# A change to a kernel

A Trainium2 kernel in raw Bass. Each change is traced through the code before it is run; then its result is given, and at the end why.

## The reference

~~~python
import numpy as np
import jax
import jax.numpy as jnp
def _softmax(x, axis=-1):
    return jax.nn.softmax(x, axis=axis)
def _gelu(x):
    return jax.nn.gelu(x, approximate=True)
def _silu(x):
    return jax.nn.silu(x)
def _sigmoid(x):
    return jax.nn.sigmoid(x)
def _layernorm(x, axis=-1, eps=1e-5):
    m = jnp.mean(x, axis=axis, keepdims=True)
    v = jnp.var(x, axis=axis, keepdims=True)
    return (x - m) / jnp.sqrt(v + eps)
def _scatter_add(tgt, idx, src, axis=0):
    return tgt.at[idx].add(src)
def _segment_sum(src, seg, n):
    return jax.ops.segment_sum(src, seg, n)
kernel_name = 'mk_adj_preln_d1_adj_256_1eaeac'
def setup_inputs(seed: int = 0):
    np.random.seed(seed)
    _w = jnp.asarray
    def _rec_inputs():
        import jax
        import jax.numpy as jnp
        _gk = jax.random.key(seed)
        x = -0.0005207 + 1.001 * jax.random.normal(jax.random.fold_in(_gk, 1), (8, 2048, 256), jnp.float32)
        _w = (1.0 + jnp.arange(2048, dtype=jnp.float32)) ** -0.5
        _w = _w / _w.mean()
        _pij = jnp.clip(0.00390625 * _w[:, None] * _w[None, :], 0.0, 1.0)
        _a = jax.random.uniform(jax.random.fold_in(_gk, 2), (8, 2048, 2048)) < _pij
        adj = _a.astype(jnp.int32)
        return x, adj
    x, adj = _rec_inputs()
    def _L0_gnn_setup():
        import jax, jax.numpy as jnp
        import numpy as np
        B, N, D = (8, 1024, 256)
        H, HO = (4, 64)
        T = 5
        NEG = -1000000000.0
        EPS = 1e-06
        key = jax.random.key(seed)
        ks = jax.random.split(key, 6)
        nodes_embed = jax.random.normal(ks[0], (B, N, D), dtype=jnp.float32)
        node_adj = jax.random.randint(ks[1], (B, N, N), 0, T + 1)
        W = jax.random.normal(ks[2], (H, D, HO), dtype=jnp.float32) * (1.0 / np.sqrt(D))
        a_src = jax.random.normal(ks[3], (H, T, HO), dtype=jnp.float32) * 0.1
        a_dst = jax.random.normal(ks[4], (H, T, HO), dtype=jnp.float32) * 0.1
        bias = jnp.zeros((H, HO), dtype=jnp.float32)
        ln_gamma = jnp.ones((H, HO), dtype=jnp.float32)
        ln_beta = jnp.zeros((H, HO), dtype=jnp.float32)
        return {'nodes_embed': nodes_embed, 'node_adj': node_adj, 'W': W, 'a_src': a_src, 'a_dst': a_dst, 'bias': bias, 'ln_gamma': ln_gamma, 'ln_beta': ln_beta}
    _L0_gnn_all = _L0_gnn_setup()
    _L0_gnn_in = {k: v for k, v in _L0_gnn_all.items() if k in ('W', 'a_src', 'a_dst', 'bias', 'ln_gamma', 'ln_beta', )}
    del _L0_gnn_all
    return {
        "x": x,
        "adj": adj,
        "L0_gnn_W": _L0_gnn_in["W"],
        "L0_gnn_a_src": _L0_gnn_in["a_src"],
        "L0_gnn_a_dst": _L0_gnn_in["a_dst"],
        "L0_gnn_bias": _L0_gnn_in["bias"],
        "L0_gnn_ln_gamma": _L0_gnn_in["ln_gamma"],
        "L0_gnn_ln_beta": _L0_gnn_in["ln_beta"],
    }
def reference(x, adj, L0_gnn_W, L0_gnn_a_src, L0_gnn_a_dst, L0_gnn_bias, L0_gnn_ln_gamma, L0_gnn_ln_beta):
    import jax
    import jax.numpy as jnp
    def _L0_gnn_ref(nodes_embed, node_adj, W, a_src, a_dst, bias, ln_gamma, ln_beta):
        import jax, jax.numpy as jnp
        import numpy as np
        B, N, D = (8, 1024, 256)
        H, HO = (4, 64)
        T = 5
        NEG = -1000000000.0
        EPS = 1e-06
        h = jnp.einsum('bnd,hde->bhne', nodes_embed, W)
        e_src = jnp.einsum('bhne,hte->bhtn', h, a_src)
        e_dst = jnp.einsum('bhne,hte->bhtn', h, a_dst)
        n_types = a_src.shape[1]
        weight = jnp.zeros(h.shape[:2] + (h.shape[2], h.shape[2]), dtype=h.dtype)
        for t in range(n_types):
            mask = (node_adj == t + 1).astype(h.dtype)[:, None]
            weight = weight + mask * (e_src[:, :, t, :, None] + e_dst[:, :, t, None, :])
        weight = jax.nn.leaky_relu(weight, negative_slope=0.01)
        weight = jnp.where(node_adj[:, None] == 0, NEG, weight)
        attention = jax.nn.softmax(weight, axis=-1)
        dst = jnp.einsum('bhij,bhje->bhie', attention, h) + bias[None, :, None, :]
        out = jax.nn.relu(dst) + h
        mu = out.mean(axis=-1, keepdims=True)
        var = out.var(axis=-1, keepdims=True)
        out = (out - mu) / jnp.sqrt(var + EPS) * ln_gamma[None, :, None, :] + ln_beta[None, :, None, :]
        b, hh, n, e = out.shape
        return out.transpose(0, 2, 1, 3).reshape(b, n, hh * e)
    h = jnp.maximum(_layernorm(x, axis=-1), 0.0)
    x = x + _L0_gnn_ref(h, adj, L0_gnn_W, L0_gnn_a_src, L0_gnn_a_dst, L0_gnn_bias, L0_gnn_ln_gamma, L0_gnn_ln_beta)
    return x
_drawn_inputs = setup_inputs
def setup_inputs(seed=0):
    import zlib
    import numpy as np
    out = dict(_drawn_inputs(seed))
    spreads = {'L0_gnn_bias': (0.0, 0.1), 'L0_gnn_ln_gamma': (1.0, 0.2), 'L0_gnn_ln_beta': (0.0, 0.1)}
    factors = {}
    for name, (base, spread) in spreads.items():
        noise = np.random.default_rng([zlib.crc32(name.encode()), seed]).standard_normal(out[name].shape)
        drawn = base * np.exp(spread * noise) if base else spread * noise
        out[name] = jnp.asarray(drawn.astype(out[name].dtype))
    for name, factor in factors.items():
        out[name] = (out[name] * factor).astype(out[name].dtype)
    return out
~~~

## The kernel

This version passes the check below. Parts that the changes do not touch are left out, as marked.

~~~python
from contextlib import ExitStack
import concourse.bass as bass
from concourse import mybir
P = 128
HEADS, HEAD_DIM, TYPES = 4, 64, 5
DIM = HEADS * HEAD_DIM
KC = DIM // P
AUG = HEAD_DIM + 1
PROJ = 2 * HEADS * TYPES
SRC, DST = 0, HEADS * TYPES
GCOLS = HEADS * 4 * AUG
UNIT_TILES = 4
UNIT = UNIT_TILES * P
# ... lines 14 to 17 left out
START = 24
def done(n):
    return n + START + 1
def freed(n, depth):
    return n + START + 1 - depth
def wait_apart(engine, semaphore, value, passed):
    engine.wait_ge(semaphore, value)
    engine.sem_inc(passed, 1)
F32, F16, BF16, I32 = mybir.dt.float32, mybir.dt.float16, mybir.dt.bfloat16, mybir.dt.int32
# ... lines 27 to 30 left out
def build(nc, x, adj, W, a_src, a_dst, bias, gamma, beta, out):
    batches, nodes, _ = x.shape
    tiles = nodes // P
    all_tiles = batches * tiles
    units = all_tiles // UNIT_TILES
    batch_units = tiles // UNIT_TILES
    groups = tiles // 4
    x_rows = x.rearrange("b n d -> (b n) d")
    adj_rows = adj.rearrange("b n m -> (b n) m")
    out_rows = out.rearrange("b n d -> (b n) d")
    h_dram = nc.dram_tensor("h_rows", (batches * nodes, DIM), F32).ap()
    uv_dram = nc.dram_tensor("uv_rows", (batches * nodes, GCOLS), F16).ap()
    score_dram = nc.dram_tensor("score_rows", (batches * nodes, PROJ), F32).ap()
    scoreT_dram = nc.dram_tensor("score_cols", (PROJ, batches * nodes), F32).ap()
    hsum_dram = nc.dram_tensor("h_sum", (batches, 2 * HEADS * AUG), F16).ap()
    keep = ExitStack()
    with keep:
        def sb(stack, name, shape, dt):
            return stack.enter_context(nc.sbuf_tensor(name, shape, dt))
# ... lines 50 to 57 left out
        beta_b = sb(keep, "beta_b", [P, DIM], F32)
        rho = sb(keep, "rho", [P, all_tiles, HEADS], F32)
        neg_d = sb(keep, "neg_d", [P, batches * HEADS * tiles], F32)
        eps = sb(keep, "eps", [P, 2], F32)
        extremes = sb(keep, "extremes", [P, 3, HEADS], F32)
        degree = sb(keep, "degree", [P, all_tiles + 8], F32)
        sum_aa = sb(keep, "sum_aa", [P, 2 * UNIT_TILES], F32)
        verdict = sb(keep, "verdict", [P, 1], I32)
        edge = [sb(keep, f"edge{i}", [P, tiles * P], I32) for i in (0, 1)]
# ... lines 67 to 72 stand in the diff
            xt = [sb(early, f"xt{q}", [P, tiles, DIM], F32) for q in (0, 1)]
            x_loaded = [sem(early, f"x_loaded{q}") for q in (0, 1)]
            setup_block(nc, sb, ps, sem, W, a_src, a_dst, bias, gamma, beta, wx, ident16, ident32,
# ... lines 76 to 85 stand in the diff
def setup_block(nc, sb, ps, sem, W, a_src, a_dst, bias, gamma, beta, wx, ident16, ident32,
                bias_b, gamma_b, beta_b, eps, extremes, sum_aa, x_rows, xt, x_loaded):
    tiles = xt[0].shape[1]
    with ExitStack() as s:
# ... lines 90 to 96 left out
        projected = sem(s, "projected")
        with nc.Block() as block:
            @block.sync
            def _(sp):
# ... lines 101 to 107 stand in the diff
                    for h in range(HEADS):
                        row, col = (h % 2) * HEAD_DIM, first + h * TYPES
                        with nc.allow_non_contiguous_dma(reason="1280 numbers, once"):
                            sp.dma_start(a_t[row:row + HEAD_DIM, h // 2, col:col + TYPES],
                                         a[h].rearrange("t e -> e t")).then_inc(a_loaded, 16)
                for row, to in ((bias, bias_b), (gamma, gamma_b), (beta, beta_b)):
                    flat = row.rearrange("h e -> (h e)").rearrange("(o n) -> o n", o=1)
                    sp.dma_start(to[:, :], flat.to_broadcast([P, DIM])).then_inc(broadcast, 16)
# ... lines 116 to 148 left out
            def _(dve):
                dve.wait_ge(transposed, 1)
                nc.vector.tensor_copy(w_t[:], w_ps[:]).then_inc(w_ready, 1)
                dve.wait_ge(projected, 1)
# ... lines 153 to 159 stand in the diff
    COPY_LAG, ACROSS_LAG, EXP_LAG, HI_LAG = 4, 7, 9, 12
    PRODUCT_LAG, SCORE_LAG, SUM_LAG, UV_LAG = 1, 2, 3, 5
    edge, a_row, edge_loaded, cast_done, a_turned = casts
    with ExitStack() as s:
        haug = [sb(s, f"haug{q}", [P, tiles, HEADS, AUG], F32) for q in (0, 1)]
        score = [sb(s, f"score{q}", [P, tiles, PROJ], F32) for q in (0, 1)]
        scoreT = [sb(s, f"scoreT{q}", [PROJ, span], F32) for q in (0, 1)]
# ... lines 167 to 169 left out
        rstd = [sb(s, f"rstd{q}", [P, tiles], F32) for q in (0, 1)]
        shift = [sb(s, f"shift{q}", [P, tiles], F32) for q in (0, 1)]
        normed = [sb(s, f"normed{i}", [P, DIM], F32) for i in range(4)]
        normed_t = [sb(s, f"normed_t{i}", [P, KC, 4 * P], F32) for i in (0, 1)]
# ... lines 174 to 180 stand in the diff
        batch_max = sb(s, "batch_max", [P, 3, HEADS], F32)
        pair_max = sb(s, "pair_max", [P, pairs, HEADS], F32)
        t_ps = [ps(s, f"t_ps{i}", [P, KC, 2 * P], F32) for i in (0, 1)]
        h_ps = [ps(s, f"h_ps{i}", [P, 512], F32) for i in range(4)]
# ... lines 185 to 189 left out
        normed_done, transposed = sem(s, "normed_done"), sem(s, "transposed")
        t_copied, h_made, h_copied = sem(s, "t_copied"), sem(s, "h_made"), sem(s, "h_copied")
        e_copied, sT_made, sT_copied = sem(s, "e_copied"), sem(s, "sT_made"), sem(s, "sT_copied")
        tiles_added, sum_made, sum_copied = (sem(s, "tiles_added"), sem(s, "sum_made"),
                                             sem(s, "sum_copied"))
        exps_done, whole_done = sem(s, "exps_done"), sem(s, "whole_done")
        hi_done, lo_done, max_done = sem(s, "hi_done"), sem(s, "lo_done"), sem(s, "max_done")
        pair_max_done = sem(s, "pair_max_done")
        rows_stored = [sem(s, f"rows_stored{q}") for q in (0, 1)]
# ... lines 199 to 204 stand in the diff
            return None if isinstance(b, int) and b == 0 else (b - 1, 1 - q, slot - lag + slots)
        def all_batches(engine, slots_of_batch):
            for q in (0, 1):
                slots_of_batch(q, q)
            if steps > 2:
                with engine.Fori(1, steps - 1) as i:
# ... lines 211 to 216 left out
        def is_at(b, last):
            return isinstance(b, int) and b == last
        with nc.Block() as block:
            @block.gpsimd
            def _(pool):
                for one in (stats_done, mv_done, dev_done, rstd_done, shift_done, normed_done,
# ... lines 223 to 225 left out
                    pool.sem_inc(one, START)
                for one in (*x_loaded, *rows_stored, *uv_stored, sum_stored, *edge_loaded):
                    pool.sem_inc(one, 16 * START)
# ... lines 229 to 232 left out
                def split_lo(b, q, t):
                    pool.wait_ge(hi_done, done(tiles * b + t))
                    nc.gpsimd.tensor_tensor(parts[t // 4][:, t % 4, :, 1, :], whole[t % 4][:],
                                            parts[t // 4][:, t % 4, :, 0, :],
                                            ALU.subtract).then_inc(lo_done, 1)
                def add_tile(b, q, t):
                    rows = haug[q][:].rearrange("p t h e -> p t (h e)")
                    pool.wait_ge(h_copied, done(tiles * b + t))
# ... lines 241 to 246 left out
                    nc.gpsimd.tensor_tensor(tile_sum[q][:], rows[:, 0, :] if t == 1 else tile_sum[q][:],
                                            rows[:, t, :], ALU.add).then_inc(tiles_added, 1)
# ... lines 249 to 254 left out
                        if at_lo:
                            split_lo(*at_lo)
                all_batches(pool, slots)
# ... lines 258 to 290 stand in the diff
                            load_edge_tile(sp, adj_rows, edge, edge_loaded, m, m)
                    if not is_at(b, 0):
                        store_uv(b - 1, 0)
# ... lines 294 to 296 left out
                        for g in range(2, groups):
                            store_uv(b - 1, g)
                    if is_at(b, batches):
                        for m in (2, 3):
                            sp.wait_ge(cast_done, done(m - 2))
                            load_edge_tile(sp, adj_rows, edge, edge_loaded, m, m % 2)
                all_batches(sp, slots)
# ... lines 304 to 310 stand in the diff
                def take_deviation(b):
                    act.wait_ge(mv_done, done(b))
                    act.wait_ge(rstd_done, freed(b, 1))
                    nc.scalar.activation(deviation[:], mean_var[:, :, 1], ACT.Sqrt,
                                         bias=eps[:, 0:1]).then_inc(dev_done, 1)
                def norm(b, q, t):
                    if t == 0:
                        act.wait_ge(shift_done, done(b))
                    act.wait_ge(transposed, freed(pairs * b + t // 2, 2))
                    nc.scalar.activation(normed[t % 4][:], xt[q][:, t, :], ACT.Relu,
                                         scale=rstd[q][:, t:t + 1], bias=shift[q][:, t:t + 1]
                                         ).then_inc(normed_done, 1)
                def copy_h(b, q, t):
                    if t == 0:
                        act.wait_ge(rows_stored[q], 16 * (b // 2 * STORES + START))
                        act.wait_ge(sum_made, freed(b, 2))
                    act.wait_ge(h_made, done(tiles * b + t))
                    nc.scalar.activation(
                        haug[q][:, t, :, 0:HEAD_DIM],
                        h_ps[t % 4][:, 0:DIM].rearrange("p (h e) -> p h e", h=HEADS),
                        ACT.Copy).then_inc(h_copied, 1)
                def copy_across(b, q, g):
                    if g == 0:
                        act.wait_ge(rows_stored[q], 16 * (b // 2 * STORES + START))
                    act.wait_ge(sT_made, done(groups * b + g))
                    nc.scalar.activation(scoreT[q][:, g * 4 * P:(g + 1) * 4 * P], sT_ps[0:PROJ, :],
                                         ACT.Copy).then_inc(sT_copied, 1)
                def exponentials(b, q, t):
                    act.wait_ge(e_copied, done(tiles * b + t + 3))
# ... lines 340 to 346 stand in the diff
                    last.then_inc(exps_done, 1)
                def split_hi(b, q, t):
                    if t % 4 == 0:
                        act.wait_ge(uv_stored[t // 4], 16 * (b + START))
                    act.wait_ge(whole_done, done(tiles * b + t))
                    nc.scalar.activation(parts[t // 4][:, t % 4, :, 0, :],
# ... lines 353 to 376 left out
            def _(pe):
                def transpose_pair(b, r):
                    pe.wait_ge(normed_done, done(tiles * b + 2 * r + 1))
                    pe.wait_ge(t_copied, freed(pairs * b + r, 2))
# ... lines 381 to 386 left out
                def product(b, t):
                    pe.wait_ge(t_copied, done(pairs * b + t // 2))
                    pe.wait_ge(e_copied, freed(tiles * b + t, 4))
# ... lines 390 to 395 left out
                def scores_across(b, g):
                    pe.wait_ge(sT_copied, freed(groups * b + g, 1))
# ... lines 398 to 402 left out
                def add_rows(b, q):
                    pe.wait_ge(tiles_added, done((tiles - 1) * b + tiles - 2))
                    pe.wait_ge(sum_copied, freed(b, 1))
# ... lines 406 to 422 left out
            def _(dve):
                def take_stats(b, q, t):
                    if t == 0:
                        dve.wait_ge(x_loaded[q], 16 * done(b // 2))
# ... lines 427 to 429 left out
                def take_mean_var(b, t):
                    wait_apart(dve, stats_done, done(groups * b + t // 4), passed)
# ... lines 432 to 435 left out
                def invert_deviation(b, q):
                    dve.wait_ge(dev_done, done(b))
                    dve.wait_ge(normed_done, freed(tiles * b, tiles + 1))
# ... lines 439 to 444 left out
                def copy_transposed(b, r):
                    g = r // 2
                    dve.wait_ge(transposed, done(pairs * b + r))
                    dve.wait_ge(sT_made, freed(groups * b + g, 2))
                    nc.vector.tensor_copy(normed_t[g % 2][:, :, r % 2 * 2 * P:(r % 2 + 1) * 2 * P],
                                          t_ps[r % 2][:]).then_inc(t_copied, 1)
                def copy_score(b, q, t):
                    if t == 0:
                        dve.wait_ge(rows_stored[q], 16 * (b // 2 * STORES + START))
                    dve.wait_ge(h_copied, done(tiles * b + t))
                    nc.vector.tensor_copy(score[q][:, t, :], h_ps[t % 4][:, DIM:DIM + PROJ]
                                          ).then_inc(e_copied, 1)
                def make_uv(b, q, t):
                    if t % 4 == 0:
                        dve.wait_ge(exps_done, done(groups * b + t // 4))
                    dve.wait_ge(lo_done, freed(tiles * b + t, 4))
                    for n, factor in ((0, u_exp), (1, v_exp)):
                        last = nc.vector.scalar_tensor_tensor(
# ... lines 463 to 466 left out
                def take_pair_max(b, q, r):
                    dve.wait_ge(h_copied, done(tiles * b + 2 * r + 1))
                    if r == 0:
                        dve.wait_ge(max_done, done(3 * b - 3))
                    nc.vector.tensor_reduce(
                        pair_max[:, r, :],
                        haug[q][:, 2 * r:2 * r + 2, :, 0:HEAD_DIM].rearrange("p t h e -> p h t e"),
                        axis=AX.XY, op=ALU.max, apply_absolute_value=True).then_inc(pair_max_done, 1)
                def take_sum(b):
                    dve.wait_ge(sum_made, done(b))
                    dve.wait_ge(sum_stored, 16 * (b + START))
                    nc.vector.tensor_copy(hsum[:, 0, :], sum_ps[0:1, 0:HEADS * AUG]).then_inc(max_done, 1)
                def take_sum_lo(b):
                    dve.wait_ge(max_done, done(3 * b + 1))
                    nc.vector.tensor_tensor(hsum[:, 1, :], sum_ps[0:1, 0:HEADS * AUG], hsum[:, 0, :],
                                            ALU.subtract).then_inc(sum_copied, 1)
# ... lines 483 to 491 stand in the diff
                    nc.vector.tensor_reduce(
                        batch_max[:, 0, :], pair_max[:].rearrange("p r h -> p h r"), axis=AX.X, op=ALU.max)
                    for n, first in ((1, DST), (2, SRC)):
                        last = nc.vector.tensor_reduce(
                            batch_max[:, n, :],
                            score[q][:, :, first:first + HEADS * TYPES:TYPES].rearrange("p t h -> p h t"),
# ... lines 498 to 543 left out
def load_edge_tile(sp, adj_rows, edge, edge_loaded, m, slot):
    sp.dma_start(edge[slot][:], adj_rows[bass.ds(m * P, P), :]).then_inc(edge_loaded[slot], 16)
def cast_edge_tile(nc, act, edge, a_row, edge_loaded, degree, cast_done, m, slot):
    act.wait_ge(edge_loaded[slot], 16 * done(m // 2))
    nc.scalar.activation(a_row[slot][:].rearrange("p t c -> p (t c)"), edge[slot][:], ACT.Copy,
# ... lines 549 to 555 stand in the diff
    by_act = (1, 3)
    T_AHEAD, AV_AHEAD, CAST_AHEAD = 5, 3, 6
    half_tiles = tiles // 2
    body = 2 * UNIT_TILES
    edge, a_row, edge_loaded, cast_done, a_turned = casts
    with ExitStack() as s:
# ... lines 562 to 568 stand in the diff
        y = [sb(s, f"y{i}", [P, UNIT_TILES, DIM], F32) for i in (0, 1)]
        seg = [sb(s, f"seg{i}", [P, UNIT_TILES, 4 * AUG], F32) for i in (0, 1)]
        av = [sb(s, f"av{i}", [P, UNIT_TILES, HEADS, AUG], F32) for i in (0, 1)]
        both = sb(s, "both", [P, UNIT_TILES, 2 * AUG], F32)
        num = sb(s, "num", [P, UNIT_TILES, AUG], F32)
        v_part = sb(s, "v_part", [P, UNIT_TILES, AUG], F32)
        rden = sb(s, "rden", [P, UNIT_TILES], F32)
        o = [sb(s, f"o{i}", [P, UNIT_TILES, HEAD_DIM], F32) for i in (0, 1)]
        sq = sb(s, "sq", [P, UNIT_TILES, HEAD_DIM], F32)
# ... lines 578 to 590 left out
        uv_loaded, passed = sem(s, "uv_loaded"), sem(s, "passed")
# ... lines 592 to 607 left out
        with nc.Block() as block:
            @block.gpsimd
            def _(pool):
                for one in (at_done, unit_ready, degree_done, lone_done, av_made,
# ... lines 612 to 614 left out
                    pool.sem_inc(one, START)
                for one in (*own_loaded, *s_loaded, *y_stored, uv_loaded):
                    pool.sem_inc(one, 16 * START)
                def add_beta(k, q):
                    pool.wait_ge(own_loaded[q], 16 * (2 * (k // 2) + 2 + START))
# ... lines 620 to 622 left out
                def take_v_part(g, i):
                    h, q = i % HEADS, i // HEADS % 2
                    if h == 0:
                        pool.wait_ge(av_copied, done(g + UNIT_TILES - 1))
# ... lines 627 to 651 left out
                with pool.Fori(1, passes // body) as r:
# ... lines 653 to 655 left out
            @block.sync
            def _(sp):
                def load_scores(p, unit, h):
                    row = SRC + h * TYPES
# ... lines 660 to 684 stand in the diff
                    sp.dma_start(y[q][:], unit_rows(x_rows, k)).then_inc(own_loaded[q], 16)
                    for h in range(HEADS):
                        p = HEADS * k + h
                        sp.wait_ge(masks_done, done(chunks * p - 1))
                        load_scores(p + 3, k + (h + 3) // HEADS, (h + 3) % HEADS)
                        sp.wait_ge(cast_done, done(p + CAST_AHEAD - 1))
                        load_edge_tile(sp, adj_rows, edge, edge_loaded, (p + CAST_AHEAD + 1) % all_tiles,
                                       (h + CAST_AHEAD + 1) % 2)
                        if h == 3 and not first:
# ... lines 694 to 710 stand in the diff
            @block.scalar
            def _(act):
                def cast(m, slot):
                    act.wait_ge(a_turned, freed(2 * m + 1, 4))
                    cast_edge_tile(nc, act, edge, a_row, edge_loaded, degree, cast_done, m, slot)
                def take_at(m, parity, it, half):
                    if it == 0 and half == 0:
                        act.wait_ge(masks_done, freed(chunks * m, chunks * HEADS + 1))
                    act.wait_ge(a_turned, done(2 * m + half))
                    nc.scalar.activation(
                        at[parity][:, half_tiles * half:half_tiles * (half + 1), it * P:(it + 1) * P],
                        a_ps[half][:], ACT.Square,
                        accum_out=squares[parity][:, 2 * it + half:2 * it + half + 1]
                    ).then_inc(at_done, 1)
                def mark_lone(n, slot):
                    act.wait_ge(degree_done, done(n))
                    act.wait_ge(av_made, freed(n, 2))
                    nc.scalar.activation(lone[slot][:], ident16[:], ACT.Relu, bias=neg_degree[slot][:]
                                         ).then_inc(lone_done, 1)
                def take_av(n, parity, it):
                    if it == 0:
                        act.wait_ge(av_used, freed(n, HEADS + 1))
                    act.wait_ge(av_made, done(n))
                    nc.scalar.activation(av[parity][:, it, :, :].rearrange("p h e -> p (h e)"),
                                         av_ps[it % 2][:, 0:HEADS * AUG], ACT.Copy
                                         ).then_inc(av_copied, 1)
                def compare(p, parity, h, c):
                    slot = by_act.index(c)
                    if slot == 0:
                        act.wait_ge(s_loaded[h], 16 * done(p // HEADS))
                        act.wait_ge(unit_ready, done(p // HEADS))
                    act.wait_ge(masks_done, freed(chunks * p + c, chunks))
                    for j in range(4):
                        col = h * tiles + 4 * c + j
                        last = nc.scalar.activation(step[slot][:, j, :], s_row[:, h, :], ACT.Relu,
                                                    scale=STEP, bias=step_now[parity][:, col:col + 1])
                    last.then_inc(step_done, 1)
                def take_products(p, h, pair):
# ... lines 749 to 751 left out
                    nc.scalar.activation(seg[h % 2][:, 2 * pair:2 * pair + 2, :],
                                         m_ps[pair][:, :, 0:4 * AUG], ACT.Copy).then_inc(m_copied, 1)
# ... lines 754 to 757 left out
                def turn(p, i, first, last):
# ... lines 759 to 763 left out
                    cast(p + CAST_AHEAD, (i + CAST_AHEAD) % 2)
                    take_products(p, h, 0)
                    take_av(p + AV_AHEAD, n // UNIT_TILES % 2, n % UNIT_TILES)
                    mark_lone(p + AV_AHEAD + 1, (n + 1) % 2)
                    if not first:
                        head_deviation(p - 2)
                    if not last:
                        compare(*ahead, by_act[1])
# ... lines 772 to 789 stand in the diff
                    with act.Fori(1, passes // body - 1) as r:
                        for i in range(body):
                            turn(r * body + i, i, False, False)
# ... lines 793 to 797 left out
            def _(pe):
                def transpose(m, i, half):
                    if half == 0:
                        pe.wait_ge(cast_done, done(m))
                    pe.wait_ge(at_done, freed(2 * m + half, 2))
                    for j in range(half_tiles):
                        last = nc.tensor.transpose(a_ps[half][:, j, :],
                                                   a_row[i % 2][:, half_tiles * half + j, :], ident16[:])
                    last.then_inc(a_turned, 1)
                def multiply_a(n, i, q, c):
                    parity, it = i // UNIT_TILES % 2, i % UNIT_TILES
                    out = av_ps[it % 2][:, 0:HEADS * AUG]
                    if c == 0:
                        pe.wait_ge(av_copied, freed(n, 2))
                        pe.wait_ge(at_done, done(2 * n + 1))
                    for j in range(4 * c, 4 * c + 4):
# ... lines 814 to 820 stand in the diff
                        for part in (0, 1):
                            first = (2 * q + part) * HEADS * AUG
                            last = nc.tensor.matmul(out, lone[it % 2][:], hsum[:, first:first + HEADS * AUG],
                                                    start=False, stop=part == 1)
                        last.then_inc(av_made, 1)
                def multiply_m(p, i, pair, q, c):
# ... lines 827 to 829 left out
                    if pair == 0:
                        pe.wait_ge(masks_done, done(chunks * p + c))
                    for it in (2 * pair, 2 * pair + 1):
# ... lines 833 to 851 stand in the diff
                        q = i // tiles
                        q_ahead = (i + AV_AHEAD) // tiles % 2
                        if (i + AV_AHEAD) % tiles == 0:
                            pe.wait_ge(uv_loaded, 16 * (2 * batch_units * (2 * r + q + 2) + START))
                        for c in range(chunks):
                            multiply_m(p, i, 0, q, c)
                            multiply_a(p + AV_AHEAD, i + AV_AHEAD, q_ahead, c)
# ... lines 859 to 863 left out
            def _(dve):
# ... lines 865 to 869 left out
                def finish_steps(g, i):
# ... lines 871 to 879 left out
                    def times_rho():
                        dve.wait_ge(folded, done(g))
                        rows = rho[:, bass.ds(g // HEADS * UNIT_TILES, UNIT_TILES), h]
# ... lines 883 to 900 left out
                    def relu_add_h():
                        own(5)
                        if h == 0:
                            dve.wait_ge(own_loaded[parity], 16 * (2 * (g // body) + 2 + START))
# ... lines 905 to 940 left out
                def turn(p, i, finish):
# ... lines 942 to 945 left out
                    if h == 0:
                        dve.wait_ge(at_done, done(2 * (UNIT_TILES * k + UNIT_TILES - 1) + 1))
# ... lines 948 to 952 left out
                    for c in range(chunks):
# ... lines 954 to 957 left out
                        if c in by_act:
                            dve.wait_ge(step_done, done(len(by_act) * p + by_act.index(c)))
# ... lines 960 to 971 left out
                        for j in range(4 * c, 4 * c + 4):
                            last = nc.vector.scalar_tensor_tensor(
# ... lines 974 to 980 left out
                def negate_degree(n, slot):
                    dve.wait_ge(cast_done, done(n))
# ... lines 983 to 1001 left out
def verdict_block(nc, sb, ps, sem, all_tiles, extremes, degree, sum_aa, verdict):
    with ExitStack() as s:
# ... lines 1004 to 1009 left out
        with nc.Block() as block:
            @block.vector
            def _(dve):
                nc.vector.tensor_reduce(sums[:, 0:1], degree[:, 0:all_tiles], axis=AX.X, op=ALU.add)
                nc.vector.tensor_reduce(sums[:, 1:2], sum_aa[:], axis=AX.X, op=ALU.add).then_inc(summed, 1)
# ... lines 1015 to 1034 left out
def general_block(nc, sb, ps, sem, batches, tiles, all_tiles, x_rows, adj_rows, out_rows, h_dram,
                  score_dram, scoreT_dram, ident32, bias_b, gamma_b, beta_b, eps, verdict):
    span = tiles * P
    with ExitStack() as s:
        edge = sb(s, "g_edge", [P, span], I32)
# ... lines 1040 to 1066 left out
        with nc.Block() as block:
            @block.sync
            def _(sp):
                wrong = sp.value_load(verdict[0:1, 0:1], min_val=0, max_val=1)
                with sp.If(wrong > 0):
                    for one in (head_done, product_done):
                        sp.sem_inc(one, 1)
                    sp.sem_inc(y_stored, 16)
                    with sp.Fori(0, all_tiles) as n:
                        rows = bass.ds(n * P, P)
                        b = n // tiles
                        sp.wait_ge(y_stored, 16 * n + 16)
                        for to, row in ((edge, adj_rows), (source, score_dram), (h_own, h_dram),
                                        (x_own, x_rows)):
                            sp.dma_start(to[:], row[rows, :]).then_inc(own_loaded, 16)
                        for h in range(HEADS):
                            sp.wait_ge(head_done, HEADS * n + h + 1)
                            first = DST + h * TYPES
                            sp.dma_start(target[:], scoreT_dram[first:first + TYPES,
                                                                bass.ds(b * span, span)]
                                         .rearrange("(o t) n -> o t n", o=1)
                                         .to_broadcast([P, TYPES, span])).then_inc(head_loaded, 16)
# ... lines 1089 to 1092 left out
                        sp.dma_start(out_rows[rows, :], o[:]).then_inc(y_stored, 16)
# ... lines 1094 to 1134 left out
            def _(dve):
# ... lines 1136 to 1138 left out
                with dve.If(wrong > 0):
                    with dve.Fori(0, all_tiles) as n:
# ... lines 1141 to 1146 left out
                        for h in range(HEADS):
                            dve.wait_ge(head_loaded, 16 * HEAD * (HEADS * n + h + 1))
                            for t in range(TYPES):
# ... lines 1150 to 1152 left out
                                to = weight if t == 0 else target[:, t, :]
# ... lines 1154 to 1194 left out
def kernel(**inputs):
# ... lines 1196 to 1206 left out
    shape = inputs["x"].shape
# ... lines 1208 to 1210 left out
~~~

## The check

Each version is built for the chip and then run in the instruction-level simulator with its race detector on. The run must end, and the outputs must be finite and agree with the reference within bounds. A version can fail by a data race, a semaphore race, a deadlock, NaN or inf, wrong values, a read of memory that it has not written, or a refusal by the build. The simulator fills memory that was never written with NaN and refuses most reads of bytes that still belong to an earlier tile. The race detector takes semaphore waits and drains, with what follows from them, as order. Queue order serves between TensorE's matmuls and transposes, except in the row-tile case below; on another engine it does not order a compute instruction's write after an earlier compute instruction's read, whatever the distance. It also counts as data races, when nothing orders them, two engines on one PSUM bank and 32-partition quadrant, reads included; two matmuls from different row tiles of one tiling mode into one bank and quadrant; and two Pool instructions in which different Q7 cores both read or both write the same 16 partitions, the cores being counted from each operand's start partition. A wait on an engine's compute instruction covers its earlier compute instructions. Most reads of SBUF or PSUM bytes last written under another tensor's name are refused, padding included.

## Change 1, to the kernel above

~~~diff
--- before.py
+++ after.py
@@ -67,6 +67,7 @@
         a_row = [sb(keep, f"a_row{i}", [P, tiles, P], BF16) for i in (0, 1)]
         edge_loaded = [sem(keep, f"edge_loaded{i}") for i in (0, 1)]
         cast_done, a_turned = sem(keep, "cast_done"), sem(keep, "a_turned")
+        uv0 = sb(keep, "uv0", [P, tiles, HEADS, 4 * AUG], F16)
         casts = (edge, a_row, edge_loaded, cast_done, a_turned)
         with ExitStack() as early:
             wx = sb(early, "wx", [P, KC, DIM + PROJ], F32)
@@ -76,10 +77,10 @@
                         bias_b, gamma_b, beta_b, eps, extremes, sum_aa, x_rows, xt, x_loaded)
             rows_block(nc, sb, ps, sem, batches, tiles, groups, x_rows, adj_rows, wx, ident32, rho,
                        neg_d, eps, extremes, h_dram, uv_dram, score_dram, scoreT_dram, hsum_dram,
-                       xt, x_loaded, degree, casts)
+                       xt, x_loaded, degree, casts, uv0)
         edges_block(nc, sb, ps, sem, batches, tiles, units, batch_units, x_rows, adj_rows, out_rows,
                     h_dram, uv_dram, scoreT_dram, hsum_dram, ident16, bias_b, gamma_b, beta_b,
-                    rho, neg_d, eps, degree, sum_aa, casts)
+                    rho, neg_d, eps, degree, sum_aa, casts, uv0)
         verdict_block(nc, sb, ps, sem, all_tiles, extremes, degree, sum_aa, verdict)
         general_block(nc, sb, ps, sem, batches, tiles, all_tiles, x_rows, adj_rows, out_rows, h_dram,
                       score_dram, scoreT_dram, ident32, bias_b, gamma_b, beta_b, eps, verdict)
@@ -101,7 +102,7 @@
                 for h in range(HEADS):
                     sp.dma_start(wx[:, :, h * HEAD_DIM:(h + 1) * HEAD_DIM],
                                  W[h].rearrange("(k p) e -> p k e", p=P)).then_inc(loaded, 16)
-                sp.dma_start(xt[0][:], x_rows[0:tiles * P, :].rearrange("(t p) d -> p t d", p=P)
+                sp.dma_start(xt[0][:], x_rows[x_rows.shape[0] - tiles * P:, :].rearrange("(t p) d -> p t d", p=P)
                              ).then_inc(x_loaded[0], 16)
                 sp.wait_ge(a_clear, 1)
                 for first, a in ((SRC, a_src), (DST, a_dst)):
@@ -153,7 +154,7 @@
                 nc.vector.tensor_copy(wx[:, :, DIM:DIM + PROJ], v_ps[:, :, 0:PROJ])
 def rows_block(nc, sb, ps, sem, batches, tiles, groups, x_rows, adj_rows, wx, ident32, rho, neg_d,
                eps, extremes, h_dram, uv_dram, score_dram, scoreT_dram, hsum_dram, xt, x_loaded,
-               degree, casts):
+               degree, casts, uv0):
     pairs = tiles // 2
     steps = batches // 2
     span = tiles * P
@@ -174,7 +175,6 @@
         u_exp = sb(s, "u_exp", [P, tiles, HEADS], F32)
         v_exp = sb(s, "v_exp", [P, tiles, HEADS], F32)
         whole = [sb(s, f"whole{i}", [P, HEADS, 2 * AUG], F32) for i in range(4)]
-        parts = [sb(s, f"parts{g}", [P, 4, HEADS, 2, 2 * AUG], F16) for g in range(groups)]
         ones = sb(s, "ones", [P, 1], F32)
         hsum = sb(s, "hsum", [1, 2, HEADS * AUG], F16)
         tile_sum = [sb(s, f"tile_sum{q}", [P, HEADS * AUG], F32) for q in (0, 1)]
@@ -199,6 +199,10 @@
         uv_stored = [sem(s, f"uv_stored{g}") for g in range(groups)]
         sum_stored, passed = sem(s, "sum_stored"), sem(s, "passed")
         STORES = HEADS + 2
+        parts = [uv0[:, 4 * g:4 * g + 4, :, :].rearrange("p t h (l e) -> p t h l e", l=2)
+                 for g in range(groups)]
+        def at(b):
+            return batches - 1 - b
         def lagging(b, q, slot, lag, slots):
             if slot >= lag:
                 return None if isinstance(b, int) and b == batches else (b, q, slot - lag)
@@ -258,33 +262,35 @@
             @block.sync
             def _(sp):
                 def load(b, q):
-                    rows = x_rows[bass.ds(b * span, span), :].rearrange("(t p) d -> p t d", p=P)
+                    rows = x_rows[bass.ds(at(b) * span, span), :].rearrange("(t p) d -> p t d", p=P)
                     sp.dma_start(xt[q][:], rows).then_inc(x_loaded[q], 16)
                 def store_uv(b, g):
-                    sp.wait_ge(lo_done, done(tiles * b + 4 * g + 3))
-                    four = uv_dram[bass.ds(b * span + g * 4 * P, 4 * P), :]
+                    if is_at(b, batches - 1):
+                        return
+                    wait_apart(sp, lo_done, done(tiles * b + 4 * g + 3), passed)
+                    four = uv_dram[bass.ds(at(b) * span + g * 4 * P, 4 * P), :]
                     sp.dma_start(four.rearrange("(t p) c -> p t c", p=P),
-                                 parts[g][:].rearrange("p t h l e -> p t (h l e)")
+                                 uv0[:, 4 * g:4 * g + 4, :, :].rearrange("p t h c -> p t (h c)")
                                  ).then_inc(uv_stored[g], 16)
                 def store_rows(b, q):
-                    rows = bass.ds(b * span, span)
-                    sp.wait_ge(h_copied, done(tiles * b + tiles - 1))
+                    rows = bass.ds(at(b) * span, span)
+                    wait_apart(sp, h_copied, done(tiles * b + tiles - 1), passed)
                     for h in range(HEADS):
                         cols = slice(h * HEAD_DIM, (h + 1) * HEAD_DIM)
                         sp.dma_start(h_dram[rows, cols].rearrange("(t p) e -> p t e", p=P),
                                      haug[q][:, :, h, 0:HEAD_DIM]).then_inc(rows_stored[q], 16)
-                    sp.wait_ge(e_copied, done(tiles * b + tiles - 1))
+                    wait_apart(sp, e_copied, done(tiles * b + tiles - 1), passed)
                     sp.dma_start(score_dram[rows, :].rearrange("(t p) c -> p t c", p=P),
                                  score[q][:]).then_inc(rows_stored[q], 16)
                     wait_apart(sp, sT_copied, done(groups * b + groups - 1), passed)
                     sp.dma_start(scoreT_dram[:, rows], scoreT[q][:]).then_inc(rows_stored[q], 16)
                 def store_sum(b):
-                    sp.wait_ge(sum_copied, done(b))
-                    sp.dma_start(hsum_dram[bass.ds(b, 1), :], hsum[:].rearrange("o l c -> o (l c)")
+                    wait_apart(sp, sum_copied, done(b), passed)
+                    sp.dma_start(hsum_dram[bass.ds(at(b), 1), :], hsum[:].rearrange("o l c -> o (l c)")
                                  ).then_inc(sum_stored, 16)
                 def slots(b, q):
                     if not (is_at(b, batches - 1) or is_at(b, batches)):
-                        sp.wait_ge(normed_done, done(tiles * b - 1))
+                        wait_apart(sp, normed_done, done(tiles * b - 1), passed)
                         load(b + 1, 1 - q)
                     if is_at(b, batches):
                         for m in (0, 1):
@@ -304,7 +310,7 @@
                 for q in (0, 1):
                     sp.wait_ge(rows_stored[q], 16 * (START + STORES * steps))
                 for g in range(groups):
-                    sp.wait_ge(uv_stored[g], 16 * (START + batches))
+                    sp.wait_ge(uv_stored[g], 16 * (START + batches - 1))
                 sp.wait_ge(sum_stored, 16 * (START + batches))
             @block.scalar
             def _(act):
@@ -340,7 +346,7 @@
                     act.wait_ge(whole_done, freed(tiles * b + t + 3, tiles))
                     for first, scale, to in (
                             (DST, 1.0, u_exp[:, t:t + 4, :]), (DST, 0.01, v_exp[:, t:t + 4, :]),
-                            (SRC, 0.99, rho[:, bass.ds(b * tiles + t, 4), :])):
+                            (SRC, 0.99, rho[:, bass.ds(at(b) * tiles + t, 4), :])):
                         last = nc.scalar.activation(
                             to, score[q][:, t:t + 4, first:first + HEADS * TYPES:TYPES], ACT.Exp,
                             scale=scale)
@@ -483,9 +489,9 @@
                 def take_batch_max(b, q):
                     dve.wait_ge(e_copied, done(tiles * b + tiles - 1))
                     dve.wait_ge(max_done, done(3 * b - 1))
-                    dve.wait_ge(pair_max_done, done(pairs * b + pairs - 1))
+                    wait_apart(dve, pair_max_done, done(pairs * b + pairs - 1), passed)
                     nc.vector.tensor_scalar(
-                        neg_d[:, bass.ds(b * (HEADS * tiles), HEADS * tiles)].rearrange(
+                        neg_d[:, bass.ds(at(b) * (HEADS * tiles), HEADS * tiles)].rearrange(
                             "p (h t) -> p h t", h=HEADS),
                         score[q][:, :, DST:DST + HEADS * TYPES:TYPES].rearrange("p t h -> p h t"),
                         -1.0, None, ALU.mult)
@@ -549,7 +555,7 @@
                          accum_out=degree[:, bass.ds(m, 1)]).then_inc(cast_done, 1)
 def edges_block(nc, sb, ps, sem, batches, tiles, units, batch_units, x_rows, adj_rows, out_rows,
                 h_dram, uv_dram, scoreT_dram, hsum_dram, ident16, bias_b, gamma_b, beta_b,
-                rho, neg_d, eps, degree, sum_aa, casts):
+                rho, neg_d, eps, degree, sum_aa, casts, uv0):
     all_tiles = UNIT_TILES * units
     passes = all_tiles
     chunks = tiles // 4
@@ -562,7 +568,7 @@
         at = [sb(s, f"at{i}", [P, tiles, UNIT], BF16) for i in (0, 1)]
         mask = [sb(s, f"mask{i}", [P, tiles, UNIT], BF16) for i in (0, 1)]
         step = [sb(s, f"step{i}", [P, 4, UNIT], BF16) for i in range(len(by_act))]
-        uv = sb(s, "uv", [P, 2 * tiles, HEADS, 4 * AUG], F16)
+        uv = [uv0, sb(s, "uv1", [P, tiles, HEADS, 4 * AUG], F16)]
         hsum = sb(s, "hsum_b", [P, 2 * 2 * HEADS * AUG], F16)
         s_row = sb(s, "s_row", [P, HEADS, UNIT], F32)
         h_own = [sb(s, f"h_own{i}", [P, UNIT_TILES, DIM], F32) for i in (0, 1)]
@@ -660,25 +666,29 @@
                     cols = bass.ds(unit % units * UNIT, UNIT)
                     sp.dma_start(s_row[:, h, :], scoreT_dram[row:row + 1, cols].to_broadcast([P, UNIT])
                                  ).then_inc(s_loaded[h], 16)
-                def load_uv(g):
-                    q, part = g // batch_units % 2, g % batch_units
-                    rows = uv_dram[bass.ds(g % units * UNIT, UNIT), :]
-                    to = uv[:, bass.ds(q * tiles + part * UNIT_TILES, UNIT_TILES), :, :]
-                    sp.dma_start(to.rearrange("p t h c -> p t (h c)"),
-                                 rows.rearrange("(t p) c -> p t c", p=P)).then_inc(uv_loaded, 16)
+                def load_sums(g, q, part):
                     width = 2 * HEADS * AUG // batch_units
-                    row = hsum_dram[bass.ds(g // batch_units % batches, 1), bass.ds(part * width, width)]
-                    sp.dma_start(hsum[:, bass.ds((q * batch_units + part) * width, width)],
-                                 row.to_broadcast([P, width])).then_inc(uv_loaded, 16)
+                    row = hsum_dram[bass.ds(g // batch_units % batches, 1), part * width:(part + 1) * width]
+                    first = (q * batch_units + part) * width
+                    sp.dma_start(hsum[:, first:first + width], row.to_broadcast([P, width])
+                                 ).then_inc(uv_loaded, 16)
+                def load_uv(g, q, part):
+                    at = (g - batch_units) % (units - batch_units) + batch_units
+                    rows = uv_dram[bass.ds(at * UNIT, UNIT), :]
+                    sp.dma_start(uv[q][:, part * UNIT_TILES:(part + 1) * UNIT_TILES, :, :].rearrange(
+                        "p t h c -> p t (h c)"),
+                        rows.rearrange("(t p) c -> p t c", p=P)).then_inc(uv_loaded, 16)
                 def unit_rows(dram, k):
                     return dram[bass.ds(k * UNIT, UNIT), :].rearrange("(t p) d -> p t d", p=P)
                 def store(k, q):
                     sp.wait_ge(y_done, done(HEADS * k + HEADS - 1))
                     sp.dma_start(unit_rows(out_rows, k), y[q][:]).then_inc(y_stored[q], 16)
-                def unit(k, q, first):
+                def unit(k, u, first):
+                    q = u % 2
                     sp.wait_ge(m_made, done(2 * (k // batch_units * tiles) - 1))
-                    sp.wait_ge(uv_loaded, 16 * (2 * (k + batch_units) + START))
-                    load_uv(k + batch_units)
+                    wait_apart(sp, uv_loaded, 16 * (2 * (k + batch_units) + START), passed)
+                    load_uv(k + batch_units, 1 - u // batch_units, u % batch_units)
+                    load_sums(k + batch_units, 1 - u // batch_units, u % batch_units)
                     sp.wait_ge(h_used, freed(HEADS * k, HEADS + 1))
                     sp.dma_start(h_own[q][:], unit_rows(h_dram, k)).then_inc(own_loaded[q], 16)
                     sp.wait_ge(y_stored[q], 16 * (k // 2 + START))
@@ -694,17 +704,18 @@
                             store(k - 1, 1 - q)
                 for h in range(3):
                     load_scores(h, 0, h)
-                for g in range(batch_units):
-                    load_uv(g)
-                    m = 4 + g
-                    if m <= CAST_AHEAD:
-                        sp.wait_ge(cast_done, done(m - 2))
-                        load_edge_tile(sp, adj_rows, edge, edge_loaded, m, m % 2)
-                unit(0, 0, True)
-                unit(1, 1, False)
-                with sp.Fori(1, units // 2) as i:
-                    for q in (0, 1):
-                        unit(2 * i + q, q, False)
+                for part in range(batch_units):
+                    load_sums(0, 0, part)
+                    sp.sem_inc(uv_loaded, 16)
+                for m in range(4, CAST_AHEAD + 1):
+                    sp.wait_ge(cast_done, done(m - 2))
+                    load_edge_tile(sp, adj_rows, edge, edge_loaded, m, m % 2)
+                for u in range(2 * batch_units):
+                    unit(u, u, u == 0)
+                if batches > 2:
+                    with sp.Fori(1, batches // 2) as i:
+                        for u in range(2 * batch_units):
+                            unit(2 * batch_units * i + u, u, False)
                 store(units - 1, 1)
                 for q in (0, 1):
                     sp.wait_ge(y_stored[q], 16 * (START + units // 2))
@@ -772,18 +783,22 @@
                     take_at(p + T_AHEAD, m // UNIT_TILES % 2, m % UNIT_TILES, 0)
                     take_products(p, h, 1)
                     take_at(p + T_AHEAD, m // UNIT_TILES % 2, m % UNIT_TILES, 1)
-                for m in range(T_AHEAD):
+                for n in (0, 1):
+                    mark_lone(n, n)
+                for m in range(UNIT_TILES):
                     for half in (0, 1):
-                        take_at(m, m // UNIT_TILES, m % UNIT_TILES, half)
-                    if m + 2 < CAST_AHEAD:
+                        take_at(m, 0, m, half)
+                    if m < 2:
                         cast(m + 2, m % 2)
-                    if m == UNIT_TILES - 1:
-                        for c in by_act:
-                            compare(0, 0, 0, c)
-                for n in range(AV_AHEAD + 1):
-                    mark_lone(n, n % 2)
-                    if n < AV_AHEAD:
-                        take_av(n, 0, n)
+                for c in by_act:
+                    compare(0, 0, 0, c)
+                for n in range(AV_AHEAD):
+                    take_av(n, 0, n)
+                    if n + 2 <= AV_AHEAD:
+                        mark_lone(n + 2, n % 2)
+                        cast(n + 4, n % 2)
+                for half in (0, 1):
+                    take_at(4, 1, 0, half)
                 for i in range(body):
                     turn(i, i, i < 2, False)
                 if passes > 2 * body:
@@ -814,7 +829,7 @@
                         for part in (0, 1):
                             v = slice((2 * part + 1) * AUG, (2 * part + 2) * AUG)
                             nc.tensor.matmul(out, at[parity][:, j, it * P:(it + 1) * P],
-                                             uv[:, q * tiles + j, :, v], start=j == 0 and part == 0,
+                                             uv[q][:, j, :, v], start=j == 0 and part == 0,
                                              stop=False)
                     if c == chunks - 1:
                         pe.wait_ge(lone_done, done(n))
@@ -833,19 +848,21 @@
                         for j in range(4 * c, 4 * c + 4):
                             last = nc.tensor.matmul(m_ps[pair][:, it % 2, 0:4 * AUG],
                                                     mask[i % 2][:, j, it * P:(it + 1) * P],
-                                                    uv[:, q * tiles + j, h, :], start=j == 0,
+                                                    uv[q][:, j, h, :], start=j == 0,
                                                     stop=j == tiles - 1)
                     if c == chunks - 1:
                         last.then_inc(m_made, 1)
                     elif pair == 1:
                         last.then_inc(chunk_used, 1)
-                for m in range(T_AHEAD):
+                for m in range(UNIT_TILES):
                     for half in (0, 1):
                         transpose(m, m, half)
                 pe.wait_ge(uv_loaded, 16 * (2 * batch_units + START))
                 for n in range(AV_AHEAD):
                     for c in range(chunks):
                         multiply_a(n, n, 0, c)
+                for half in (0, 1):
+                    transpose(UNIT_TILES, UNIT_TILES, half)
                 with pe.Fori(0, batches // 2) as r:
                     for i in range(2 * tiles):
                         p = 2 * tiles * r + i
~~~

### Trace

1. The diff, hunk by hunk.
- `uv0` [P, 16, 4, 260] F16 joins `keep`: 16·1040·2 = 33,280 bytes per partition.
- It is passed to `rows_block` and `edges_block`.
- Setup loads the last batch of x into `xt[0]`.
- `parts` becomes views of `uv0`, and `at(b)` = 7 − b reverses the batch order.
- SP in rows: reversed addresses, several `wait_apart`, no `store_uv` for step 7, final `uv_stored` count lowered by one.
- ACT and DVE: `rho` and `neg_d` indices reversed.
- Edges: `uv` becomes `[uv0, uv1]`; `load_uv` is split into `load_sums` and `load_uv`; units are unrolled by eight.
- ACT and PE prologues are reordered; PE reads `uv[q][:, j, ...]`.

2. Numbers: batches 8, tiles 16, units 32, batch_units 4, groups 4, pairs 8, steps 4, chunks 4.

3. Is the reversal complete? Step b takes batch 7 − b. Step 0 reads rows 14336 onward; `load(b + 1, 1 - q)` reads `at(b + 1)`, so step 7 gets row 0. `h_dram`, `score_dram`, `scoreT_dram`, `hsum_dram`, `rho` and `neg_d` all use `at(b)`. Edge tiles and `degree` are indexed by adjacency tile m, not by b, and need no reversal. `batch_max` is taken per step and feeds `extremes`, whose meaning does not depend on batch order. The printed indices agree.

4. Is `uv0` laid out as the old DRAM rows were? `"p t h (l e) -> p t h l e"` with l=2 gives e = 130, the old `parts` shape. The old store flattened (h l e), as `(h c)` does now. PE slices `(2 * part + 1) * AUG`, the v part of hi or lo. ACT writes l=0 and Pool l=1, so every byte is written, under the name `uv0`. After step 7 it holds batch 0.

5. Can step 7 overwrite `uv0` while it is being stored? `split_hi` waits `uv_stored[t // 4]` for 16·(b + 24). At b=7 that is seven stores, of steps 0 to 6, each issued after `lo_done`. The skipped store is step 7's only, and the final wait 16·(24 + 7) matches.

6. Skipping that store removes SP's wait on the last `lo_done`. Is Pool's last write then ordered before PE's read of `uv0` in `edges_block`? Nothing printed waits on it by name. The block boundary has to order it. Setup's `nc.vector.tensor_copy(wx[:, :, DIM:DIM + PROJ], ...)` carries no increment and `wx` is used by the next block, but PE's wait there on `t_copied`, a later DVE increment, covers that copy too; the boundary likely orders completed engine work as well. `uv0` takes the same kind of ordering.

7. DRAM rows of batch 0 in `uv_dram` are never written. Are they read? `(g - 4) % 28 + 4`: g=4 gives 4, g=11 gives 11, g=31 gives 31, g=32..35 give 4..7. Batch 0 is never touched, and the overhang reads batch 1, which is finite. `hsum_dram` row 0 is written by step 7.

8. Counts on `uv_loaded`. Before: two DMAs per group. Now the prologue gives, per part, one 16 from `load_sums` and one `sp.sem_inc(uv_loaded, 16)`: 128 in all, and PE's first wait is 16·(8 + 24). Could other increments meet it? `unit(0)` waits for the same full value before issuing more, so every later increment comes after it. Unit 3 brings 16·(16 + 24), the value PE waits for at i=13, r=0. The last, r=3, i=29, wants 16·(72 + 24), given by units 28..31. The totals match and each unit waits for the previous loads to land.

9. When is `uv0` overwritten? Units 4..7 use `1 - u // batch_units` = 0, with g = 8..11. They wait `m_made` for done(2·16 − 1), that is all passes of batch 0; its `multiply_a` matmuls were issued on PE earlier. Units 0..3 write fresh `uv1`. In the loop u = k mod 8, so the buffer is (k // 4 + 1) mod 2, as PE's `q` expects.

10. ACT prologue: can it wait for ever? `mark_lone(0)` and `(1)` need `degree_done` 0 and 1, and `av_made` freed(1,2) = START. `negate_degree` waits `cast_done(n)`, and casts 0 and 1 precede this block, since `load_edge_tile` for m=2,3 waited on them. The DVE prologue is left out, but previously these marks also stood before ACT's first turn. Having `lone_done` earlier can only help a DVE wait on it.

11. Tiles 0..3: `cast(2,0)` needs `a_turned` freed(5,4) = done(1), tile 0 turned; `cast(3,1)` needs done(3). PE turns 0..3 with `at_done` freed by two; ACT takes them in the same order. `compare` needs `unit_ready` and `s_loaded`; `masks_done` freed(3,4) = START.

12. PE then does `multiply_a(0)`, `(1)` with marks 0 and 1 ready. `multiply_a(2)` needs `av_copied(0)` and `lone_done(2)`: ACT does `take_av(0)`, then `mark_lone(2)`, which needs `av_made(0)`. `lone[0]` is therefore free. `cast(4,0)` needs `a_turned` done(5) and edge tile 4, which SP loads after cast 2; `cast(5,1)` needs done(7) and tile 5, loaded after cast 3. Then `take_av(2)`.

13. PE's `transpose(4, 4, half)` follows the three multiplies; it needs cast 4 and `at_done` done(6) and done(7), all given. `take_at(4, 1, 0, half)` comes last on ACT, with `masks_done` freed(16,17) = START. SP's tile 6 waits cast 4, then `unit(0)`. At turn 0, `cast(6)` needs `a_turned` done(9), tile 4 turned. No cycle.

14. Operand legality. PE reads F16 `uv` in SBUF as before, and `uv0`'s tile index is now static. The `wait_apart` calls put the wait on its own instruction and increment `passed`; order is kept. `% 28` is the first printed modulus of a register that is not a power of two, and `batches - 1 - b` subtracts a register from a constant. The Trainium skill does not say how such expressions are lowered. These are unverified rather than contradicted by a line.

15. Space: rows trades 33,280 for 33,280 and edges splits 66,560 in two equal parts. Only setup, verdict and general gain 33,280. In general, `edge` and `target` come to 49,152 in print; the rest is left out, so that total cannot be formed. The SBUF page's usable 208 KiB leaves broad room for the printed parts.

16. Forecast: the riskiest access is PE reading batch 0 straight from `uv0`, closed by the block boundary at entry and the `m_made` wait before refill. The remaining doubt is a build refusal over the new register expressions or general's space. No printed line shows a fault, so a pass is expected.

Verdict before the run: it passes the check (chance of passing: 77 in 100).

### Result

The version passed the check.

## Why change 1 passed

A near version produced NaN or inf:

~~~text
NonfiniteError: uv_rows has 532480 nan elements, 100%
~~~

From that version to this one (the hunks that bear on the fault; 5 others are left out):

~~~diff
--- before.py
+++ after.py
@@ -674,5 +674,6 @@
                                  ).then_inc(uv_loaded, 16)
                 def load_uv(g, q, part):
-                    rows = uv_dram[bass.ds(g % units * UNIT, UNIT), :]
+                    at = (g - batch_units) % (units - batch_units) + batch_units
+                    rows = uv_dram[bass.ds(at * UNIT, UNIT), :]
                     sp.dma_start(uv[q][:, part * UNIT_TILES:(part + 1) * UNIT_TILES, :, :].rearrange(
                         "p t h c -> p t (h c)"),
~~~

`store_uv` now returns for `is_at(b, batches - 1)`. Step 7 handles batch 0, so `uv_dram` rows 0 to 2047 are never written, and batch 0 is read straight from `uv0`. This breaks most easily at the prefetch overhang. `unit` loads group `k + batch_units`, and for k = 28 to 31 that is g = 32 to 35, past the last unit.

The passing version uses `at = (g - batch_units) % (units - batch_units) + batch_units`, that is (g − 4) % 28 + 4. Then g = 4 gives 4, g = 31 gives 31, and g = 32 to 35 give 4 to 7: batch 1, which step 6 stored.

The near version had `g % units`, so g = 32 gave unit 0. One `load_uv` reads 512 rows of 1040 columns, 532,480 elements. That is the message's count, and 100% fits rows that were never written.

The rule is the checker's: unwritten memory holds NaN. In the kernel before the change, the same modulus was protected by the store of batch 0.

In the near version PE's look-ahead would multiply the overhang as tiles 128 to 130. Those look-ahead products likely reach no output; not run on a chip.

The trace in hindsight. The forecast was right. Step 7 decided it: it named the unwritten batch 0 rows, evaluated the new modulus at both ends and found the overhang in batch 1. Steps 8 and 9 close the semaphore counts and the refill of `uv0`; their values recount correctly, 16·(72 + 24) at r=3, i=29 included. Step 6 rested on an inferred block boundary, step 10 partly on a left-out DVE prologue, and step 15 on a total that could not be formed. The pass settles, for the build and simulator, step 14's doubt about lowering `% 28` and step 15's about space. It does not settle the first for a chip. Step 16 ranked the direct read of `uv0` as riskiest, while the near run failed at step 7's place.

To carry over. When a change keeps one batch on chip and drops its store to DRAM, evaluate every wrapped prefetch index past the last unit and check that it never lands on the rows no longer written.
